# A change to a kernel

A Trainium2 kernel in raw Bass. Each change is traced through the code before it is run; then its result is given, and at the end why.

## The inputs

From the reference program:

~~~python
kernel_name = 'mk_decoder_preln_d1_seqx_r8_6f096d'
~~~

The reference program's inputs, by name, type and shape:

~~~text
x: float32 [4, 256, 256]
ctx_1024: float32 [4, 256, 128]
L0_attn_attn_norm_w: float32 [256]
L0_attn_ffn_norm_w: float32 [256]
L0_attn_qkv_w: float32 [768, 256]
L0_attn_o_w: float32 [256, 256]
L0_attn_ffn_up_w: float32 [1024, 256]
L0_attn_ffn_down_w: float32 [256, 512]
L0_xattn_Wq: float32 [128, 128]
L0_xattn_bq: float32 [128]
L0_xattn_Wk: float32 [128, 128]
L0_xattn_bk: float32 [128]
L0_ffn_w_gate: float32 [1024, 256]
L0_ffn_w_up: float32 [1024, 256]
L0_ffn_w_down: float32 [256, 1024]
~~~

## The kernel

This version passes the check below. Parts that the changes do not touch are left out, as marked.

~~~python
from contextlib import ExitStack
import numpy as np
import concourse.bass as bass
from concourse import mybir
F32 = mybir.dt.float32
BF16 = mybir.dt.bfloat16
I16 = mybir.dt.int16
ALU = mybir.AluOpType
ACT = mybir.ActivationFunctionType
AX = mybir.AxisListType
P = 128
B, S, H = 4, 256, 256
CTX = 128
TOK = B * S
TILES = TOK // P
HC = H // P
NH, HD, BT = 16, 16, 32
JB = P // BT
HALF = P // 2
ROPE = 4 * HD // 2
# ... lines 21 to 23 left out
FC = FF // P
# ... lines 25 to 30 left out
MASKED = -1e30
TERNARY = [("qkv", HC, 3 * H), ("o", HC, H), ("down", IC, H), ("gate", HC, FF), ("up", HC, FF), ("down2", FC, H)]
STAGE_SLOTS = 2
STAGE_COLS = 2048
R = 2
VR = 3
VW = 4
PIECES = 4
STAGES = {
# ... lines 40 to 45 left out
    "project_qkv": ("pe", 0.65, ["z_turned"], []),
    "rope": ("dve", 1.33, ["project_qkv"], [("rope_add", R)]),
    "v_out": ("act", 0.35, ["project_qkv"], [("v_write", VW)]),
    "rope_add": ("pool", 1.38, ["rope"], [("turn_qk", R)]),
# ... lines 50 to 59 stand in the diff
    "p_turned": ("act", 0.46, ["turn_p"], [("apply_p", R)]),
    "apply_p": ("pe", 0.55, ["p_turned", "spread_v"], []),
    "context": ("dve", 1.47, ["apply_p"], [("turn_c", R)]),
    "quant_c": ("act", 0.37, ["context"], []),
    "scale_c": ("pool", 0.24, ["context"], []),
# ... lines 65 to 67 left out
    "add_o": ("dve", 0.39, ["project_o", "scale_c", "centre1"], []),
    "square": ("act", 0.38, ["add_o"], []),
    "rstd2": ("pool", 1.5, ["square"], []),
    "turn_h": ("pe", 0.22, ["add_o"], []),
# ... lines 72 to 116 left out
    "butterfly": ("pool", 2.48, ["half_paired"], [("turn_q_1", R), ("turn_q_0", R)]),
# ... lines 118 to 122 left out
    "turn_q_1": ("pe", 0.2, ["quant_q_1"], []),
    "q_turned_0": ("act", 0.46, ["turn_q_0"], [("ffn_down2", R)]),
    "q_turned_1": ("act", 0.46, ["turn_q_1"], [("ffn_down2", R)]),
    "ffn_down2": ("pe", 0.87, ["q_turned_0", "q_turned_1"], []),
    "add_out": ("dve", 0.39, ["ffn_down2", "scale_q"], []),
    "store": ("sp", 0.7, ["add_out"], []),
}
FIRST_NEEDS = {"project_qkv": [("qkv_clip", 0), ("qkv_clip", 1)],
               "scale_c": [("weight_scale", 1)], "scale_a": [("weight_scale", 2)],
               "scale_f": [("weight_scale", 4)], "scale_q": [("weight_scale", 5)],
# ... lines 133 to 139 stand in the diff
EMPTIED_BY = {"turn_" + n: [n + "_turned"] for n in ("att", "z", "qk", "p", "c", "h", "a", "xln", "f")}
EMPTIED_BY |= {f"turn_q_{i}": [f"q_turned_{i}"] for i in range(2)}
EMPTIED_BY |= {"turn_x3": ["x3_paired"], "project_qkv": ["rope", "v_out"], "scores": ["shift", "shift"], "apply_p": ["context"], "project_o": ["add_o"],
               "ffn_gate": ["silu"], "ffn_value": ["gated"], "ffn_down": ["add_down"], "mix": ["add_mix"],
               "rotate": ["quant_f"],
               "gate_0": ["silu2_0"], "gate_1": ["silu2_1"], "up_0": ["gated2_0"], "up_1": ["up_copied"],
               "turn_u_0": ["u_copied"], "turn_u_1": ["u_paired"],
               "hadamard_0": ["half_copied"], "hadamard_1": ["half_paired"], "ffn_down2": ["add_out"],
               "weight_sum": ["weight_scale"], "context_qk": ["context_bias", "context_bias"],
               "energy": ["energy_sum"]}
LAST_EMPTIES = {readers[k]: (name, k) for name, readers in EMPTIED_BY.items() for k in range(len(readers))
                if readers[k] not in ("context", "gated", "weight_scale", "context_bias",
                                      "energy_sum")}
GROUPS = [(0, 1), (1, 4), (4, TILES)]
def group_of(t):
    return next(i for i, (first, after_last) in enumerate(GROUPS) if t < after_last)
TILE_RANK = [0, -30.75, 85.75, 67.25, -36.75, 71.25, 85.75, 54.75]
WEIGHT_RANK = [-4.5, 289.5, 5.5, 405, 133.5, 270]
CONTEXT_RANK = 14.5
# ... lines 159 to 165 stand in the diff
          "square3": -5.5, "rstd3": -2.5, "turn_xln": 19.5, "xln_turned": -20.5, "add_mix": 2,
          "turn_x3": -14, "x3_copied": 5.5, "x3_paired": -23.5, "rotate": -7, "square4": 2, "rstd4": -1.5,
          "largest_f": 9.5, "quant_f": 16.5, "scale_f": -10.5, "turn_f": 2.5, "gate_0": -33.5, "up_0": 215.5,
          "gate_1": -12.5, "up_1": -6.5, "silu2_0": 2, "silu2_1": 0.5, "gated2_0": 9.5, "up_copied": 2.5,
          "gated2_1": 1.5, "turn_u_0": -1, "turn_u_1": 9, "u_copied": -3, "u_paired": -1, "hadamard_0": -34,
          "hadamard_1": 22, "half_copied": 2.5, "half_paired": -35.5, "butterfly": 27.5, "largest_q": 3.5,
          "quant_q_0": 0.5, "quant_q_1": 27, "turn_q_0": -7.5, "turn_q_1": -22, "q_turned_1": 2,
          "ffn_down2": 413, "add_out": 23.5, "store": 11.5, "norm1": -20.5, "scale1": -0.5, "scale_z": -0.5}
FOLD_RANK = -25.5
SINGLE_RANK = {("stats1", 0): 41, ("stats1", 1): -1, ("stats1", 2): 35, ("stats1", 3): -3.5,
# ... lines 176 to 186 left out
               ("project_qkv", 7): -30, ("rope", 0): 129.5, ("rope", 2): -36, ("rope", 3): 18.5,
               ("rope", 4): 32.5, ("rope", 5): 25, ("rope", 6): -4, ("rope", 7): -0.5, ("v_out", 0): -6,
# ... lines 189 to 191 left out
               ("rope_add", 7): -90, ("v_write", 1): -101, ("v_write", 2): -3, ("v_write", 3): 6,
               ("v_write", 4): 3, ("v_write", 5): 110, ("v_write", 6): -20.5, ("v_write", 7): -17,
               ("spread_v", 1): 11.5, ("spread_v", 2): -54.5, ("spread_v", 3): -7.5, ("spread_v", 4): 7,
               ("spread_v", 5): -52, ("spread_v", 6): 45.5, ("spread_v", 7): -0.5, ("turn_qk", 1): -101.5,
# ... lines 196 to 204 stand in the diff
               ("exp", 2): -50, ("exp", 3): 0.5, ("exp", 4): -34, ("exp", 5): 1.5, ("exp", 7): 51,
               ("turn_p", 0): -50, ("turn_p", 1): 10.5, ("turn_p", 2): 33, ("turn_p", 3): 7,
               ("turn_p", 4): -57.5, ("turn_p", 6): 24.5, ("turn_p", 7): 14, ("p_turned", 0): -23,
               ("p_turned", 1): 68.5, ("p_turned", 2): 15, ("p_turned", 3): 7, ("p_turned", 4): 50.5,
               ("p_turned", 5): 45, ("p_turned", 6): -1.5, ("p_turned", 7): 65, ("apply_p", 0): -63,
               ("apply_p", 1): -10, ("apply_p", 2): -1.5, ("apply_p", 3): 8.5, ("apply_p", 4): -4.5,
               ("apply_p", 6): -2.5, ("apply_p", 7): 102.5, ("context", 0): -1, ("context", 1): -158,
               ("context", 2): -82, ("context", 3): -123, ("context", 5): 31, ("context", 6): -1,
               ("context", 7): -19.5, ("quant_c", 0): -12.5, ("quant_c", 1): -9, ("quant_c", 2): -67,
# ... lines 214 to 221 left out
               ("add_o", 0): 39, ("add_o", 1): -2, ("add_o", 3): 11.5, ("add_o", 4): -27, ("add_o", 5): -20,
               ("add_o", 6): -38, ("add_o", 7): 83, ("square", 0): 36, ("square", 3): -26, ("square", 4): -4.5,
# ... lines 224 to 314 left out
               ("turn_q_0", 6): 82, ("turn_q_0", 7): -19, ("turn_q_1", 1): -30.5, ("turn_q_1", 2): 4,
               ("turn_q_1", 3): -15, ("turn_q_1", 4): -70, ("turn_q_1", 5): -36.5, ("turn_q_1", 6): 11.5,
               ("turn_q_1", 7): -30.5, ("q_turned_0", 0): -0.5, ("q_turned_0", 1): 6, ("q_turned_0", 2): 3.5,
# ... lines 318 to 321 left out
               ("ffn_down2", 3): -19, ("ffn_down2", 4): -120, ("ffn_down2", 5): -34, ("ffn_down2", 6): 40.5,
               ("ffn_down2", 7): -14.5, ("add_out", 0): -0.5, ("add_out", 1): 5.5, ("add_out", 2): 6,
               ("add_out", 3): -41.5, ("add_out", 4): 2, ("add_out", 5): -74.5, ("add_out", 6): -15.5,
               ("add_out", 7): 29, ("store", 1): 1, ("store", 2): 91, ("store", 3): 54, ("store", 4): -29.5,
# ... lines 326 to 332 stand in the diff
               ("weight_out", 0): -26, ("weight_abs", 2): -48, ("weight_sum", 2): 17,
               ("weight_scale", 2): -147.5, ("weight_round", 1): -72, ("weight_out", 1): -53.5,
               ("weight_abs", 3): 48.5, ("weight_sum", 3): -3, ("weight_scale", 3): 2.5,
# ... lines 336 to 351 left out
               ("turn_att", 7): -82, ("att_turned", 7): -50}
TABLE_LOAD = 1.3
TABLE_RANK = 613.0
# ... lines 355 to 361 stand in the diff
def graph():
    nodes = {}
    for k, (name, (engine, cost, needs, readers)) in enumerate(STAGES.items()):
        if name in EMPTIED_BY:
# ... lines 366 to 372 stand in the diff
    for t in range(TILES):
        i = group_of(t)
        nodes["stats1", t][2].append(("loaded", f"tokens{i}"))
        nodes["centre1", t][2].append(("rstd1", i))
        nodes["quant_z", t][2].append(("scale1", i))
        nodes["rope", t][2].append(("scale_z", i))
        nodes["v_out", t][2].append(("scale_z", i))
        nodes["mix", t][2].extend(("att_turned", 2 * (t // 2) + i) for i in range(2))
    for i, (first, after_last) in enumerate(GROUPS):
# ... lines 382 to 386 left out
                              rank + URGENT.get("scale1", 0))
        nodes["scale_z", i] = ("pool", 0.26, [("scale1", i), ("weight_scale", 0)],
                               rank + URGENT.get("scale_z", 0))
# ... lines 390 to 401 stand in the diff
    for c in range(HC):
        nodes["qkv_round", c] = ("dve", 0.45, [("weight_scale", 0)], WEIGHT_RANK[0])
# ... lines 404 to 410 stand in the diff
        nodes["weight_abs", i] = ("act", 0.22 + (0.83 * n if i else 0.65), free, rank)
        nodes["weight_sum", i] = ("pe", 0.2, [("weight_abs", i)] + ([] if i else [("qkv_abs", 0)]), rank)
        nodes["weight_scale", i] = ("dve", 0.33, [("weight_sum", i)], rank)
# ... lines 414 to 416 left out
    for i in range(2):
        nodes["context_qk", i] = ("pe", 2.1, [("loaded", "context")], CONTEXT_RANK)
# ... lines 419 to 429 left out
        engine, cost, after, rank = nodes[node]
        nodes[node] = (engine, cost, after, rank + earlier)
    return nodes
def plan():
    nodes = graph()
# ... lines 435 to 439 left out
    waiting = {e: {name: 0 for name, _ in nodes if nodes[name, 0][0] == e} for e in order}
    table = None
    now = 0.0
    while any(waiting.values()):
        for e in order:
# ... lines 445 to 447 left out
            for node in waiting[e].items():
                _, _, after, rank = nodes[node]
# ... lines 450 to 479 left out
def build(nc, x_in, qkv_w, o_w, down_w, gate_w, upper_w, down2_w, first_in, context_in, rope_in, mask_in, up_in,
          had_in, v_scratch, x_out):
    with ExitStack() as stack:
        def sb(name, shape, dt=F32):
            return stack.enter_context(nc.sbuf_tensor(name, shape, dt))
        def sem(name):
            return stack.enter_context(nc.semaphore(name))
        first = sb("first", [P, H + P + P // 2 + NH // 4])
        norm1w, ident, own_head = first[:, 0:H], first[:, H:H + P], first[:, H + P + P // 2:]
# ... lines 489 to 493 left out
        mask = sb("mask", [P, NH // 2 * BT], BF16)
        up_tables = sb("up_tables", [P, HC + HC * 2 * INTER])
        norm2w, upw = up_tables[:, 0:HC], up_tables[:, HC:].rearrange("p (c m) -> p c m", c=HC)
        had_tables = sb("had_tables", [P, P + HC * P])
        had, had256 = had_tables[:, 0:P], had_tables[:, P:].rearrange("p (c m) -> p c m", c=HC)
# ... lines 499 to 501 left out
        wv = [w[:, :].rearrange("p (c m) -> p c m", c=c) for w, (_, c, m) in zip(ternary, TERNARY)]
# ... lines 503 to 508 left out
        attT = sb("attT", [P, B, HC, S])
        attm = sb("attm", [P, 3, 2 * B])
        xs = sb("xs", [P, TILES, H])
        xhat = sb("xhat", [P, TILES, H])
        z = sb("z", [P, TILES, H])
        zT = sb("zT", [P, TILES, HC, P], BF16)
        rc = sb("rc", [P, R, 2 * H])
        rs = sb("rs", [P, R, 2 * H])
# ... lines 517 to 523 stand in the diff
        ctx = sb("ctx", [P, R, H])
        cT = sb("cT", [P, R, HC, P], BF16)
        junk = sb("junk", [P, H], BF16)
        junk3 = sb("junk3", [P, H], BF16)
        junk4 = sb("junk4", [P, H], BF16)
        hT = sb("hT", [P, R, HC, P])
        ga = sb("ga", [P, R, INTER])
        aT = sb("aT", [P, R, IC, P], BF16)
        xT = sb("xT", [P, R, HC, P])
        xc = sb("xc", [P, R, P])
        x4T = sb("x4T", [P, R, HC, P])
        fq = sb("fq", [P, R, H])
        fT = sb("fT", [P, R, HC, P], BF16)
# ... lines 537 to 543 left out
        bn = sb("bn", [P, TILES, 6])
        mv = sb("mv", [P, TILES, 2])
        sc = sb("sc", [P, TILES, 48])
        heads = sb("heads", [P, R, 2, NH])
        banks = stack.enter_context(nc.psum_tensor("banks", [P, BANKS, 512], F32))
        x_loaded = [sem(f"x_loaded{t}") for t in range(len(GROUPS))]
        weight_loaded = [sem(f"weight_loaded{i}") for i in range(len(TERNARY))]
        first_loaded, context_loaded, rope_loaded = sem("first_loaded"), sem("context_loaded"), sem("rope_loaded")
# ... lines 552 to 558 stand in the diff
        names += ["norm1", "rstd1", "scale1", "scale_z", "turn_att"]
        done = {n: sem("done_" + n) for n in names}
        weight_added, weight_total, weight_scaled = sem("weight_added"), sem("weight_total"), sem("weight_scaled")
        weight_rounded, weight_integer = sem("weight_rounded"), sem("weight_integer")
        context_product = sem("context_product")
        energy_ready, energy_largest = sem("energy_ready"), sem("energy_largest")
# ... lines 565 to 571 stand in the diff
        def qkv_chunk(buffer, c):
            return buffer[:, c * qkv_part:(c + 1) * qkv_part]
        def raw_weight(i):
            _, c, m = TERNARY[i]
            if i in (3, 4):
                late = uT[:, :, :, :].rearrange("p r c m -> p (r c m)") if i == 3 else gu[:, :, :].rearrange("p r f -> p (r f)")
# ... lines 578 to 585 stand in the diff
            return banks[:, TAKEN[name, t, k][0], :]
        def half_scores(t, r):
            return place("scores", t, r)[:, 0:2 * P]
        def free_of(name, t, k=0):
            i, before = TAKEN[name, t, k]
            return bank_free[i], before
        def ended(stage, t):
            if stage not in LAST_EMPTIES:
                return done[stage], t + 1
            name, k = LAST_EMPTIES[stage]
            free, before = free_of(name, t, k)
            return free, before + 1
        block = stack.enter_context(nc.Block())
        @block.sync
        def _(sp):
            def load(dst, src, s):
                sp.dma_start(dst, src).then_inc(s, 16)
            def load_weight(i, src):
                load(raw_weight(i).rearrange("p (c m) -> p c m", c=TERNARY[i][1]), src.rearrange("(c p) m -> p c m", p=P),
                     weight_loaded[i])
            def load_tokens(first, last):
                load(xs[:, first:last, :], x_in[first * P:last * P, :].rearrange("(t p) m -> p t m", p=P),
# ... lines 608 to 619 left out
            def fetch(i):
                w = 3 + i // PIECES
                if w == 5:
                    sp.wait_ge(qkv_integer, HC)
                src = (gate_w, upper_w, down2_w)[w - 3].rearrange("(c p) m -> p c m", p=P)
                per = TERNARY[w][1] * TERNARY[w][2] // PIECES
                first_of = i % PIECES * per
# ... lines 627 to 630 left out
                sp.dma_start(dst[:, c:c + n, cols], src[:, c:c + n, cols]).then_inc(weight_loaded[w], 16)
            def v_write(t):
                sp.wait_ge(*ended("v_out", t))
                if t == 0:
                    sp.wait_ge(vs_set, 1)
                sp.dma_start(v_scratch[t * P:(t + 1) * P, :],
                             vs[:, t % VW].rearrange("p h g d -> p (h g d)")).then_inc(v_written[t % VW], 16)
# ... lines 638 to 644 stand in the diff
                for h4 in range(4):
# ... lines 646 to 666 stand in the diff
        @block.gpsimd
        def _(pool):
            steps = [0]
            def step(ins):
                steps[0] += 1
                ins.then_inc(pool_step, 1)
                pool.wait_ge(pool_step, steps[0])
            g = nc.gpsimd
            g.memset(ones[:, :], 1.0).then_inc(consts_set, 1)
            g.memset(vs[:, :, :, :, HD:HD + 1], 1.0).then_inc(vs_set, 1)
# ... lines 677 to 684 stand in the diff
                half, both, tmp = (sc[:, first:after_last, k] for k in (40, 3, 42))
                step(g.tensor_scalar(tmp, mv[:, first:after_last, 1], 1.0 + EPS, EPS * EPS, ALU.mult, ALU.add))
                g.tensor_tensor(both, tmp, half, ALU.pow).then_inc(done["norm1"], 1)
            def rstd1(i):
                first, after_last = GROUPS[i]
                half, rstd, shift, tmp = (sc[:, first:after_last, k] for k in (40, 0, 12, 43))
                step(g.tensor_scalar(tmp, mv[:, first:after_last, 1], EPS, 1.0, ALU.add, ALU.mult))
                step(g.tensor_tensor(rstd, tmp, half, ALU.pow))
                step(g.tensor_tensor(shift, mv[:, first:after_last, 0], rstd, ALU.mult))
                g.tensor_scalar(shift, shift, -1.0, 1.0, ALU.mult, ALU.mult).then_inc(done["rstd1"], 1)
            def scale_z(i):
# ... lines 696 to 699 left out
                g.tensor_scalar(sc[:, first:after_last, 6], sc[:, first:after_last, 20], wscale[:, 0:1], 1.0 / QMAX,
                                ALU.mult, ALU.mult).then_inc(done["scale_z"], 1)
# ... lines 702 to 707 left out
            def energy_norm(i):
                free, before = free_of("energy", i)
                pool.wait_ge(free, before + 1)
                g.tensor_scalar(att[:, i % 2, :], att[:, i % 2, :], attm[:, 2, i:i + 1], -1.0 / S,
                                ALU.mult, ALU.add).then_inc(attention_ready, 1)
            def fold(_):
                pool.wait_ge(up_loaded, 16)
                for c in range(HC):
                    last = g.tensor_scalar(upw[:, c, :], upw[:, c, :], norm2w[:, c:c + 1], 1.0, ALU.mult, ALU.mult)
                    last.then_inc(up_ready, 1)
# ... lines 718 to 729 left out
            def dequant(t, at, out, w, stage, unit=1.0):
                pool.wait_ge(*ended(stage, t))
# ... lines 732 to 735 left out
            def scale_c(t):
                dequant(t, 22, 7, 1, "context").then_inc(done["scale_c"], 1)
# ... lines 738 to 744 left out
            def gated2_1(t):
                pool.wait_ge(*ended("silu2_1", t))
                pool.wait_ge(*ended("up_copied", t))
                u = gu[:, t % R, 512:]
                g.tensor_tensor(u, u, upc[:, t % R, :], ALU.mult).then_inc(done["gated2_1"], 1)
            def butterfly(t):
                if t == TILES - 1:
                    pool.wait_ge(last_half_summed, 1)
                else:
                    pool.wait_ge(*ended("half_paired", t))
                if t == TILES - 1:
                    pool.wait_ge(done["turn_z"], FF // H)
                elif t >= R:
                    pool.wait_ge(done["turn_q_0"], t - R + 1)
                    pool.wait_ge(done["turn_q_1"], t - R + 1)
# ... lines 760 to 764 left out
            def rope_add(t):
                pool.wait_ge(*ended("rope", t))
                if t >= R:
                    pool.wait_ge(done["turn_qk"], t - R + 1)
# ... lines 769 to 786 left out
            run = {"weight_round": weight_round, "scale_z": scale_z, "scale_c": scale_c,
# ... lines 788 to 794 left out
        def _(act):
# ... lines 796 to 804 left out
            def weight_abs(i):
                _, c, m = TERNARY[i]
                n = c * m if i else m
                act.wait_ge(weight_loaded[i], 16 if i < 3 else 16 * PIECES)
# ... lines 809 to 819 left out
            def context_bias(i):
                act.wait_ge(context_product, i + 1)
                for k in range(2):
                    a.activation(qkx[:, i, k * 512:(k + 1) * 512], place("context_qk", i, k), ACT.Identity,
                                 bias=bqk[:, i:i + 1]).then_inc(free_of("context_qk", i, k)[0], 1)
# ... lines 825 to 830 left out
            def att_turned(i):
                turned("att", i, attT[:, i // 2, :, (i % 2) * P:(i % 2 + 1) * P], None)
            def turned(name, t, out, before, integers=False):
                made = "turn_" + name
                act.wait_ge(done[made], t + 1)
                if before and t >= R:
                    act.wait_ge(done[before], t - R + 1)
                if integers:
                    src = place(made, t).bitcast(I16)[:, 0:out.shape[1] * P].rearrange("p (c m) -> p c m", m=P)
                    ins = a.activation(out, src, ACT.Copy, bias=-float(WORD))
                else:
                    src = place(made, t)[:, 0:out.shape[1] * P].rearrange("p (c m) -> p c m", m=P)
                    ins = a.copy(out, src)
                ins.then_inc(free_of(made, t)[0], 1)
            def z_turned(t):
                turned("z", t, zT[:, t], None, True)
            def v_out(t):
                act.wait_ge(done["project_qkv"], t + 1)
                act.wait_ge(done["scale_z"], group_of(t) + 1)
                if t >= VW:
                    act.wait_ge(v_written[t % VW], 16 * (t // VW))
                a.activation(vs[:, t % VW, :, :, 0:HD],
# ... lines 853 to 861 stand in the diff
                a.activation(p, p, ACT.Exp, scale=HD ** -0.5).then_inc(done["exp"], 1)
            def p_turned(t):
                turned("p", t, pT[:, t % R], "apply_p")
            def c_turned(t):
                turned("c", t, cT[:, t % R], "project_o", True)
            def square(t):
                act.wait_ge(*ended("add_o", t))
# ... lines 869 to 871 left out
            def square3(t):
                act.wait_ge(*ended("add_down", t))
                if t:
                    act.wait_ge(done["square3"], t)
                a.activation(junk3[:, :], xs[:, t, :], ACT.Square, scale=-float(H), bias=sc[:, t, 13:14],
                             accum_out=sc[:, t, 15:16]).then_inc(done["square3"], 1)
            def square4(t):
                act.wait_ge(done["rotate"], t + 1)
                if t:
                    act.wait_ge(done["square4"], t)
                a.activation(junk4[:, :], place("rotate", t)[:, 0:H], ACT.Square,
# ... lines 883 to 885 left out
            def silu(t):
# ... lines 887 to 890 left out
                a.activation(ga[:, t % R, :], place("ffn_gate", t), ACT.Silu,
                             scale=sc[:, t, 4:5]).then_inc(free_of("ffn_gate", t)[0], 1)
# ... lines 893 to 896 left out
            def quant_c(t):
                quantise(t, 22, ctx[:, t % R, :], "context").then_inc(done["quant_c"], 1)
            def quant_f(t):
                if t >= R:
                    act.wait_ge(done["turn_f"], t - R + 1)
                quantise(t, 26, place("rotate", t)[:, 0:H], "largest_f",
                         fq[:, t % R, :]).then_inc(free_of("rotate", t)[0], 1)
# ... lines 904 to 913 left out
            def x3_copied(t):
                act.wait_ge(done["turn_x3"], t + 1)
                if t >= R:
                    act.wait_ge(*ended("x3_paired", t - R))
                a.copy(xc[:, t % R, :], place("turn_x3", t)[:, 0:P]).then_inc(done["x3_copied"], 1)
            def f_turned(t):
                turned("f", t, fT[:, t % R], "up_1", True)
            def silu2(t, n):
# ... lines 922 to 925 left out
                a.activation(gu[:, t % R, 512 * n:512 * (n + 1)], place(f"gate_{n}", t), ACT.Silu,
                             scale=sc[:, t, 10:11]).then_inc(free_of(f"gate_{n}", t)[0], 1)
            def up_copied(t):
# ... lines 929 to 931 left out
                a.activation(upc[:, t % R, :], place("up_1", t), ACT.Copy,
                             scale=sc[:, t, 11:12]).then_inc(free_of("up_1", t)[0], 1)
            def copied(made, t, out, before):
                act.wait_ge(done[made], t + 1)
                if t >= R:
                    act.wait_ge(*ended(before, t - R))
                a.copy(out, place(made, t)).then_inc(free_of(made, t)[0], 1)
# ... lines 939 to 946 left out
            run = {"weight_abs": weight_abs, "weight_out": weight_out, "qkv_out": qkv_out,
# ... lines 948 to 959 left out
        def _(pe):
# ... lines 961 to 966 left out
            def turn_tile(name, t, src, chunks, after):
                pe.wait_ge(*ended(after, t))
                out = claim(name, t)
                for c in range(chunks):
                    last = nc.tensor.transpose(out[:, c * P:(c + 1) * P], src[:, c * P:(c + 1) * P], ident)
                last.then_inc(done[name], 1)
            def turn_integers(name, t, src, chunks, after):
                pe.wait_ge(*ended(after, t))
                out = claim(name, t).bitcast(BF16)
                words = src.bitcast(BF16).rearrange("p (m two) -> p two m", two=2)[:, 0]
                for c in range(chunks):
                    last = nc.tensor.transpose(out[:, c * P:(c + 1) * P], words[:, c * P:(c + 1) * P], identb)
                last.then_inc(done[name], 1)
            def product(out, left, right, chunks):
                for c in range(chunks):
                    last = m(out, left[:, c, :], right[:, c, :], start=(c == 0), stop=(c == chunks - 1))
# ... lines 983 to 990 left out
            def context_qk(i):
                pe.wait_ge(context_loaded, 16)
                for n in range(2):
                    last = m(claim("context_qk", i, n), wqkT[:, i * CTX:(i + 1) * CTX],
                             ctxT[:, n * 512:(n + 1) * 512], start=True, stop=True)
                last.then_inc(context_product, 1)
# ... lines 997 to 1005 left out
            def turn_att(i):
                pe.wait_ge(attention_ready, i + 1)
                out = claim("turn_att", i)
                for c in range(HC):
                    last = nc.tensor.transpose(out[:, c * P:(c + 1) * P], att[:, i % 2, c * P:(c + 1) * P], ident)
                last.then_inc(done["turn_att"], 1)
            def turn_z(t):
                if t == 0:
                    pe.wait_ge(first_loaded, 16)
                turn_integers("turn_z", t, z[:, t, :], HC, "quant_z")
            def project_qkv(t):
                pe.wait_ge(*ended("z_turned", t))
                if t == 0:
                    pe.wait_ge(qkv_ready, HC)
                left = zT[:, t]
                product(claim("project_qkv", t, 0), left, w_qkv[:, :, 0:2 * H], HC)
                product(claim("project_qkv", t, 1)[:, 0:H], left, w_qkv[:, :, 2 * H:3 * H],
                        HC).then_inc(done["project_qkv"], 1)
            def turn_qk(t):
                turn_tile("turn_qk", t, rot[:, t % R, :], 4, "rope_add")
# ... lines 1026 to 1035 stand in the diff
                for r, j in parts:
                    m(half_scores(t, r)[BT * j:BT * (j + 1), :], identb[HALF * r:HALF * (r + 1), HALF * r:HALF * r + BT],
                      mask[HALF * r:HALF * (r + 1), :], start=True, stop=False, skip_group_check=True,
                      tile_position=(HALF * r, BT * j))
# ... lines 1040 to 1046 stand in the diff
            def turn_p(t):
                turn_tile("turn_p", t, pr[:, t % R].rearrange("p h k -> p (h k)"), 4, "exp")
            def apply_p(t):
                pe.wait_ge(*ended("p_turned", t))
                pe.wait_ge(v_spread[t % VR], 64 * (t // VR + 1))
                out = claim("apply_p", t)
                W = HD + 1
                for g in range(4):
                    by_half = 2 * (g % 2) + g // 2
                    for j in range(JB):
                        last = m(out[BT * j:BT * (j + 1), 4 * W * g:4 * W * (g + 1)],
                                 pT[:, t % R, by_half, BT * j:BT * (j + 1)], vd[:, t % VR, j, :, W * g:W * (g + 1)],
                                 start=True, stop=True, tile_position=(0, BT * j))
                last.then_inc(done["apply_p"], 1)
            def turn_c(t):
                turn_integers("turn_c", t, ctx[:, t % R, :], HC, "quant_c")
            def project_o(t):
                pe.wait_ge(*ended("c_turned", t))
                if t == 0:
                    pe.wait_ge(weight_integer, 1)
                product(claim("project_o", t)[:, 0:H], cT[:, t % R], w_o, HC).then_inc(done["project_o"], 1)
            def turn_h(t):
                turn_tile("turn_h", t, xhat[:, t, :], HC, "add_o")
            def ffn_up(name, t, n):
                pe.wait_ge(*ended("h_turned", t))
                if t == 0:
                    pe.wait_ge(up_ready, HC)
                product(claim(name, t), hT[:, t % R], upw[:, :, n * INTER:(n + 1) * INTER], HC).then_inc(done[name], 1)
            def turn_a(t):
                turn_integers("turn_a", t, ga[:, t % R, :], IC, "quant_a")
            def ffn_down(t):
                pe.wait_ge(*ended("a_turned", t))
# ... lines 1079 to 1083 left out
            def mix(t):
                b = t // HC
                pe.wait_ge(*ended("xln_turned", t))
                for i in (2 * b, 2 * b + 1):
                    pe.wait_ge(*ended("att_turned", i))
                product(claim("mix", t)[:, 0:H], xT[:, t % R], attT[:, b], HC).then_inc(done["mix"], 1)
            def turn_x3(t):
                turn_tile("turn_x3", t, xs[:, t, :], HC, "add_mix")
            def rotate(t):
                pe.wait_ge(*ended("x3_paired", t))
# ... lines 1094 to 1096 left out
                for c in range(HC):
                    last = m(out[:, c * P:(c + 1) * P], x4T[:, t % R, c, :], had256[:, c, :], start=True, stop=True)
                last.then_inc(done["rotate"], 1)
            def turn_f(t):
                turn_integers("turn_f", t, fq[:, t % R, :], HC, "quant_f")
            def gate_up(name, t, weights, n):
                pe.wait_ge(*ended("f_turned", t))
                if t == 0:
                    pe.wait_ge(weight_integer, 4)
                product(claim(name, t), fT[:, t % R], weights[:, :, 512 * n:512 * (n + 1)],
                        HC).then_inc(done[name], 1)
            def turn_u(t, n):
                turn_tile(f"turn_u_{n}", t, gu[:, t % R, 512 * n:512 * (n + 1)], 4, f"gated2_{n}")
            def hadamard(t, n):
                pe.wait_ge(*ended("u_paired", t))
                out = claim(f"hadamard_{n}", t)
                for c, chunk in enumerate((2 * n, 2 * n + 1, 2 * n + 4, 2 * n + 5)):
                    last = m(out[:, c * P:(c + 1) * P], uT[:, t % R, chunk, :], had, start=True, stop=True)
                last.then_inc(done[f"hadamard_{n}"], 1)
            def turn_q(t, n):
                turn_integers(f"turn_q_{n}", t, rotated(t)[:, 512 * n:512 * (n + 1)], 4, f"quant_q_{n}")
            def ffn_down2(t):
                pe.wait_ge(*ended("q_turned_0", t))
# ... lines 1120 to 1122 left out
                for c in range(FC):
                    if c == FC // 2:
                        pe.wait_ge(*ended("q_turned_1", t))
                    by_bits = 4 * (c // 2 % 2) + 2 * (c // 4) + c % 2
                    last = m(out, qT[:, t % R, c, :], w_down2[:, by_bits, :], start=(c == 0), stop=(c == FC - 1))
                last.then_inc(done["ffn_down2"], 1)
            run = {"weight_sum": weight_sum, "context_qk": context_qk, "energy": energy, "turn_att": turn_att,
# ... lines 1130 to 1141 left out
            pe.wait_ge(consts_set, 1)
# ... lines 1143 to 1147 left out
        def _(dve):
# ... lines 1149 to 1154 left out
            def empties(name, t, ins, k=0):
                ins.then_inc(free_of(name, t, k)[0], 1)
# ... lines 1157 to 1160 left out
            def weight_scale(i):
                _, c, m = TERNARY[i]
# ... lines 1163 to 1171 left out
            def qkv_round(c):
                raw = qkv_chunk(staging[:, 0], c)
                v.tensor_scalar(raw, raw, winv[:, 0:1], ROUND, ALU.mult, ALU.add).then_inc(qkv_rounded, 1)
# ... lines 1175 to 1208 left out
            def scale1(i):
# ... lines 1210 to 1213 left out
                step(v.tensor_tensor(largest, largest, both, ALU.mult))
                step(v.tensor_scalar(largest, largest, QMIN, None, ALU.max))
                step(v.reciprocal(inverse, largest))
                v.scalar_tensor_tensor(inverse, inverse, QMAX, both, ALU.mult, ALU.mult).then_inc(done["scale1"], 1)
            def rope(t):
                qk = place("project_qkv", t, 0).rearrange("p (g d) -> p g d", d=ROPE)
                dve.wait_ge(done["project_qkv"], t + 1)
                dve.wait_ge(done["scale_z"], group_of(t) + 1)
# ... lines 1222 to 1224 left out
                    dve.wait_ge(done["rope_add"], t - R + 1)
                def times(out, table):
                    return v.scalar_tensor_tensor(out[:, t % R, :].rearrange("p (g d) -> p g d", d=ROPE), qk,
                                                  sc[:, t, 6:7], table[:, t % 2, :].unsqueeze(1).broadcast_to(
# ... lines 1229 to 1239 stand in the diff
                    dve.wait_ge(done["turn_p"], t - R + 1)
                s = [half_scores(t, r).rearrange("p (h k) -> p h k", k=BT) for r in range(2)]
                largest = heads[:, t % R, 0, :].rearrange("p (r h) -> p r h", r=2)
                out = pr[:, t % R].rearrange("p (r h) k -> p r h k", r=2)
# ... lines 1244 to 1246 left out
                for r in range(2):
                    dve.wait_ge(dve_step, steps[0] - 1 + r)
                    empties("scores", t, v.tensor_tensor(out[:, r], s[r],
                                                           largest[:, r].unsqueeze(2).broadcast_to([P, NH // 2, BT]),
                                                           ALU.subtract), r)
            def context(t):
# ... lines 1253 to 1256 left out
                sums = place("apply_p", t)[:, 0:NH * (HD + 1)].rearrange("p (h d) -> p h d", d=HD + 1)
# ... lines 1258 to 1261 left out
                quant_scale(t, 22, c).then_inc(done["context"], 1)
            def add_o(t):
# ... lines 1264 to 1267 left out
            def gated(t):
                dve.wait_ge(*ended("silu", t))
# ... lines 1270 to 1285 left out
            def largest_f(t):
                dve.wait_ge(done["rotate"], t + 1)
                dve.wait_ge(done["rstd4"], t + 1)
                factored_quant_scale(t, 26, place("rotate", t)[:, 0:H], 2, 2).then_inc(done["largest_f"], 1)
            def gated2_0(t):
                dve.wait_ge(*ended("silu2_0", t))
# ... lines 1292 to 1298 left out
            def x3_paired(t):
                dve.wait_ge(done["x3_copied"], t + 1)
                if t >= R:
                    dve.wait_ge(done["rotate"], t - R + 1)
# ... lines 1303 to 1305 left out
            def u_paired(t):
                dve.wait_ge(*ended("u_copied", t))
# ... lines 1308 to 1311 left out
            def half_paired(t):
                dve.wait_ge(*ended("half_copied", t))
# ... lines 1314 to 1322 left out
                copy, product = hc[:, t % R, :], place("hadamard_1", t)
                v.tensor_tensor(ha[:, t % R, 0:FF // 2], copy, product, ALU.add).then_inc(last_half_summed, 1)
# ... lines 1325 to 1334 left out
            def last_q_turned_1(t):
                dve.wait_ge(done["turn_q_1"], t + 1)
                dve.wait_ge(done["ffn_down2"], t - R + 1)
                src = place("turn_q_1", t).bitcast(I16)[:, 0:4 * P].rearrange("p (c m) -> p c m", m=P)
                empties("turn_q_1", t, v.tensor_scalar(qT[:, t % R, 4:8, :], src, -float(WORD), None, ALU.add))
            def add_out(t):
                if t == TILES - 2:
                    last_q_turned_1(TILES - 1)
                dve.wait_ge(done["ffn_down2"], t + 1)
                dve.wait_ge(done["scale_q"], t + 1)
                empties("ffn_down2", t, v.scalar_tensor_tensor(
                    xs[:, t, :], place("ffn_down2", t)[:, 0:H], sc[:, t, 9:10], xs[:, t, :], ALU.mult, ALU.add))
# ... lines 1347 to 1353 stand in the diff
            for name, t in ORDER["dve"]:
                run[name](t)
def layouts(x, ctx_1024, L0_attn_attn_norm_w, L0_attn_ffn_norm_w, L0_attn_qkv_w, L0_attn_o_w, L0_attn_ffn_up_w,
            L0_attn_ffn_down_w, L0_xattn_Wq, L0_xattn_bq, L0_xattn_Wk, L0_xattn_bk, L0_ffn_w_gate, L0_ffn_w_up,
            L0_ffn_w_down):
    qk = L0_attn_qkv_w[:2 * H].reshape(2, NH // 4, 4, 2, HD // 2, H).transpose(3, 0, 1, 4, 2, 5).reshape(2 * H, H)
    val = L0_attn_qkv_w[2 * H:].reshape(NH // 4, 4, HD, H).transpose(1, 0, 2, 3).reshape(H, H)
    qkv = np.concatenate([qk, val]).T
# ... lines 1362 to 1367 left out
    later = np.arange(BT)[None, :] > (np.arange(P) % BT)[:, None]
    mask = np.tile(np.where(later, MASKED, 0.0), (1, NH // 2))
    had = np.ones((1, 1))
    sizes = {}
    while had.shape[0] < P:
        had = np.block([[had, had], [had, -had]])
        sizes[had.shape[0]] = had
# ... lines 1375 to 1392 left out
def kernel(**inputs):
# ... lines 1394 to 1397 left out
    for name, a in layouts(**{k: np.asarray(v) for k, v in inputs.items()}):
        a = np.ascontiguousarray(a)
        arrays[f"in_{name}"] = a
        args.append(nc.dram_tensor(f"in_{name}", a.shape, mybir.dt.from_np(a.dtype), kind="ExternalInput").ap())
# ... lines 1402 to 1406 left out
~~~

## The check

Each version is built for the chip and then run in the instruction-level simulator with its race detector on. The run must end, and the outputs must be finite and agree with the reference within bounds. A version can fail by a data race, a semaphore race, a deadlock, NaN or inf, wrong values, a read of memory that it has not written, or a refusal by the build. The simulator fills memory that was never written with NaN and refuses most reads of bytes that still belong to an earlier tile. The race detector takes semaphore waits and drains, with what follows from them, as order. Queue order serves between TensorE's matmuls and transposes, except in the row-tile case below; on another engine it does not order a compute instruction's write after an earlier compute instruction's read, whatever the distance. It also counts as data races, when nothing orders them, two engines on one PSUM bank and 32-partition quadrant, reads included; two matmuls from different row tiles of one tiling mode into one bank and quadrant; and two Pool instructions in which different Q7 cores both read or both write the same 16 partitions, the cores being counted from each operand's start partition. A wait on an engine's compute instruction covers its earlier compute instructions. Most reads of SBUF or PSUM bytes last written under another tensor's name are refused, padding included.

## Change 1, to the kernel above

~~~diff
--- before.py
+++ after.py
@@ -50,10 +50,8 @@
     "v_write": ("sp", 0.8, ["v_out"], []),
     "spread_v": ("sp", 2.4, ["v_write"], [("apply_p", VR)]),
     "turn_qk": ("pe", 0.44, ["rope_add"], []),
-    "qk_turned": ("act", 0.46, ["turn_qk"], [("scores", R), ("spread_k", R)]),
-    "mask_k": ("dve", 1.8, ["qk_turned"], []),
-    "spread_k": ("sp", 2.65, ["qk_turned"], [("scores", R)]),
-    "scores": ("pe", 0.58, ["spread_k"], []),
+    "qk_turned": ("act", 1.5, ["turn_qk"], [("scores", R)]),
+    "scores": ("pe", 0.58, ["qk_turned"], []),
     "shift": ("dve", 1.33, ["scores"], [("turn_p", R)]),
     "exp": ("act", 0.5, ["shift"], []),
     "turn_p": ("pe", 0.44, ["exp"], []),
@@ -133,7 +131,7 @@
                "project_o": [("weight_out", 0)], "ffn_down": [("weight_out", 1)],
                "gate_0": [("weight_out", 3)], "ffn_down2": [("weight_out", 4)], "ffn_gate": [("fold", 0)],
                "weigh1": [("loaded", "first")], "turn_z": [("loaded", "first")], "rope": [("loaded", "rope")],
-               "scores": [("loaded", "mask"), ("mask_k", 0)], "spread_v": [("clear", 0)], "rotate": [("loaded", "had")],
+               "scores": [("loaded", "mask")], "spread_v": [("clear", 0)], "rotate": [("loaded", "had")],
                "half_paired": [("weight_out", 4)]}
 WARM_UP = 14
 BANKS = 8
@@ -159,7 +157,7 @@
 ENERGY_RANK = [-28, -16.5, -2, 5, -12.5, 7.5, 9, -48]
 URGENT = {"stats1": 63.5, "weigh1": 87.5, "centre1": 39.5, "quant_z": -5.5, "turn_z": -1.5,
           "z_turned": -14.5, "project_qkv": 41, "rope": 1.5, "v_out": -0.5, "rope_add": 1.5, "v_write": -6,
-          "spread_v": 23.5, "mask_k": -5, "spread_k": 4.5, "scores": 71.5, "exp": 21, "turn_p": 1.5,
+          "spread_v": 23.5, "scores": 71.5, "exp": 21, "turn_p": 1.5,
           "p_turned": 157, "apply_p": 10, "quant_c": -1.5, "turn_c": 0.5, "project_o": -133, "square": -12,
           "rstd2": 8, "turn_h": -9.5, "h_turned": -7.5, "ffn_gate": 201.5, "ffn_value": 166.5, "silu": -6,
           "quant_a": -1.5, "scale_a": 60, "turn_a": -0.5, "a_turned": -47, "ffn_down": -17.5,
@@ -196,9 +194,8 @@
                ("turn_qk", 2): 29, ("turn_qk", 3): 1, ("turn_qk", 4): 93, ("turn_qk", 5): -4,
                ("turn_qk", 6): -137, ("turn_qk", 7): 1.5, ("qk_turned", 0): -38, ("qk_turned", 1): 14,
                ("qk_turned", 2): 0.5, ("qk_turned", 3): 84.5, ("qk_turned", 4): -48.5, ("qk_turned", 5): 19.5,
-               ("qk_turned", 6): 118, ("qk_turned", 7): 37.5, ("mask_k", 0): -3, ("spread_k", 0): -78,
-               ("spread_k", 1): -23, ("spread_k", 2): -12, ("spread_k", 3): -63.5, ("spread_k", 4): -4,
-               ("spread_k", 5): -98, ("spread_k", 6): 6.5, ("spread_k", 7): -42.5, ("scores", 0): -57.5,
+               ("qk_turned", 6): 118, ("qk_turned", 7): 37.5,
+               ("scores", 0): -57.5,
                ("scores", 1): 32.5, ("scores", 2): 2.5, ("scores", 3): 57, ("scores", 4): 44.5,
                ("shift", 0): -2, ("shift", 1): 60.5, ("shift", 2): -0.5, ("shift", 3): -109.5,
                ("shift", 5): 3.5, ("shift", 6): 1, ("shift", 7): -5.5, ("exp", 0): -93, ("exp", 1): -45.5,
@@ -326,7 +323,7 @@
                ("store", 5): 8, ("store", 6): -23, ("norm1", 0): 26.5, ("rstd1", 0): 7.5, ("scale1", 0): 37.5,
                ("scale_z", 0): -36.5, ("norm1", 1): -62, ("rstd1", 1): -10.5, ("scale1", 1): -79,
                ("scale_z", 1): 15.5, ("norm1", 2): 28, ("rstd1", 2): -139, ("scale1", 2): 14.5,
-               ("scale_z", 2): -68.5, ("clear", 0): 25.5, ("clear", 2): 15.5, ("clear", 3): -11,
+               ("scale_z", 2): -68.5, ("clear", 0): 25.5, ("clear", 2): 15.5,
                ("fold", 0): -42.5, ("qkv_abs", 0): 68, ("qkv_round", 0): 1, ("qkv_clip", 0): 54,
                ("qkv_out", 1): -58.5, ("qkv_clip", 1): -55.5, ("weight_scale", 0): 53.5,
                ("weight_abs", 1): 165.5, ("weight_sum", 1): -1, ("weight_round", 0): -51.5,
@@ -355,7 +352,7 @@
 def table_of(name):
     return "exp" if name in ("exp", "energy_exp") else "silu" if name.startswith("silu") else None
 LATENCY = {"fetch": 2.8, "sp": 2.2, "act": 0.17, "pe": 0.24, "dve": 0.13, "pool": 0.12}
-CLEAR_RANK = [4.5, 23, 0, 0]
+CLEAR_RANK = [4.5, 23, 0]
 FREE_AT = {"pool": 1.0, "dve": 1.5, "pe": 5.5, "act": 3.0}
 LOADED = {"tokens0": 3.0, "weight_qkv": 4.2, "qkv_rest": 5.9, "first": 5.4, "tokens1": 6.5, "rope": 7.5, "context": 8.8,
           "tokens2": 10.3, "weight_o": 11.2, "mask": 11.5, "weight_down": 13.2, "up": 16.0, "had": 16.6}
@@ -366,7 +363,7 @@
             last = set(EMPTIED_BY[name])
             readers = readers + [x for s in last.union(*(STAGES[l][2] for l in last)) - {name}
                                  if name in STAGES[s][2] or s in last for x in STAGES[s][3]]
-        for t in range(TILES) if name != "mask_k" else (0,):
+        for t in range(TILES):
             after = [(s, t) for s in needs] + [(s, t - n) for s, n in readers if t >= n]
             after += FIRST_NEEDS.get(name, []) if t == 0 else []
             nodes[name, t] = (engine, cost, after, TILE_RANK[t] + k + URGENT.get(name, 0))
@@ -390,12 +387,11 @@
     last = TILES - 1
     nodes["half_paired", last] = ("dve", 2.4) + nodes["half_paired", last][2:]
     nodes["butterfly", last] = ("pool", 0.1, [("half_paired", last)], nodes["butterfly", last][3])
+    nodes["add_out", last - 1][2].append(("turn_q_1", last))
     nodes["q_turned_1", last] = ("act", 0.01) + nodes["q_turned_1", last][2:]
-    nodes["spread_k", 0] = ("sp", 0.01, [("qk_turned", 0)], nodes["spread_k", 0][3])
-    nodes["spread_k", 1][2].append(("clear", 2))
     nodes["spread_v", 1][2].append(("clear", 1))
-    nodes["spread_v", 2][2].append(("clear", 3))
-    for i, spent in enumerate((0.95, 0.95, 0.95, 0.95)):
+    nodes["spread_v", 2][2].append(("clear", 2))
+    for i, spent in enumerate((0.95, 0.95, 0.95)):
         nodes["clear", i] = ("pool", spent, [], CLEAR_RANK[i])
     nodes["fold", 0] = ("pool", 2.25, [("loaded", "up")], FOLD_RANK)
     nodes["qkv_abs", 0] = ("dve", 0.85, [("loaded", "qkv_rest")], WEIGHT_RANK[0])
@@ -404,7 +400,7 @@
         nodes["qkv_out", c] = ("act", 0.70, [("qkv_round", c)], WEIGHT_RANK[0])
         nodes["qkv_clip", c] = ("dve", 0.30, [("qkv_out", c)], WEIGHT_RANK[0])
     for i in range(3 * PIECES):
-        nodes["fetch", i] = ("sp", 0.4, [("spread_k", 1 + i // 2)], WEIGHT_RANK[3 + i // PIECES])
+        nodes["fetch", i] = ("sp", 0.4, [("spread_v", i // 2)], WEIGHT_RANK[3 + i // PIECES])
     for i, (_, c, m) in enumerate(TERNARY):
         rank, n = WEIGHT_RANK[i], c * m / 1000
         free = [("loaded", f"weight_{TERNARY[i][0]}")] if i < 3 else [("fetch", PIECES * (i - 2) - 1)]
@@ -517,7 +513,7 @@
         rot = sb("rot", [P, R, 2 * H])
         vs = sb("vs", [P, VW, 4, NH // 4, HD + 1])
         vd = sb("vd", [P, VR, JB, 4, NH // 4 * (HD + 1)])
-        qkT = sb("qkT", [P, R, 4, P])
+        qhT = sb("qhT", [P, R, HC, P])
         kd = sb("kd", [P, R, HC, NH // 4, P])
         pr = sb("pr", [P, R, NH, BT])
         pT = sb("pT", [P, R, 4, P])
@@ -552,7 +548,7 @@
         mask_loaded, up_loaded, had_loaded = sem("mask_loaded"), sem("up_loaded"), sem("had_loaded")
         qkv_rest_loaded, qkv_rest_added, qkv_rounded = sem("qkv_rest_loaded"), sem("qkv_rest_added"), sem("qkv_rounded")
         qkv_integer, qkv_ready, up_ready = sem("qkv_integer"), sem("qkv_ready"), sem("up_ready")
-        consts_set, vs_set, cleared = sem("consts_set"), sem("vs_set"), [sem(f"cleared{i}") for i in range(4)]
+        consts_set, vs_set, cleared = sem("consts_set"), sem("vs_set"), [sem(f"cleared{i}") for i in range(VR)]
         bank_free = [sem(f"bank_free{i}") for i in range(BANKS)]
         dve_step, act_step, pool_step = sem("dve_step"), sem("act_step"), sem("pool_step")
         names = [n for n in STAGES if STAGES[n][0] != "sp" and n not in LAST_EMPTIES]
@@ -565,7 +561,6 @@
         energy_powers, attention_ready = sem("energy_powers"), sem("attention_ready")
         v_written = [sem(f"v_written{i}") for i in range(VW)]
         v_spread = [sem(f"v_spread{i}") for i in range(VR)]
-        k_spread = [sem(f"k_spread{i}") for i in range(R)]
         stored = sem("stored")
         last_half_summed = sem("last_half_summed")
         qkv_part = TERNARY[0][2]
@@ -578,8 +573,6 @@
                 return late[:, 0:c * m]
             at = TERNARY[1][1] * TERNARY[1][2] if i == 2 else 0
             return staging[:, 1 if i in (1, 2) else 0, at:at + c * m]
-        def k_count(t):
-            return 16 * NH // 4 * (t // R + (1 if t % R else 0))
         def rotated(t):
             return z[:, 0:FF // H, :].rearrange("p t h -> p (t h)") if t == TILES - 1 else hb[:, t % R, :]
         def place(name, t, k=0):
@@ -638,7 +631,7 @@
             def spread_v(t):
                 sp.wait_ge(v_written[t % VW], 16 * (t // VW + 1))
                 if t < VR:
-                    sp.wait_ge(cleared[(0, 1, 3)[t]], 1)
+                    sp.wait_ge(cleared[t], 1)
                 if t >= VR:
                     sp.wait_ge(done["apply_p"], t - VR + 1)
                 w = NH // 4 * (HD + 1)
@@ -646,21 +639,10 @@
                     sp.dma_start(vd[BT * h4:BT * (h4 + 1), t % VR, :, h4, :],
                                  v_scratch[t * P:(t + 1) * P, w * h4:w * (h4 + 1)].rearrange(
                                      "(j k) m -> k j m", j=JB)).then_inc(v_spread[t % VR], 16)
-            def spread_k(t):
-                if t == 0:
-                    return
-                sp.wait_ge(*ended("qk_turned", t))
-                if t == 1:
-                    sp.wait_ge(cleared[2], 1)
-                if t >= R:
-                    sp.wait_ge(done["scores"], t - R + 1)
-                for h in range(NH // 4):
-                    sp.dma_start(kd[h::NH // 4, t % R, :, h, :],
-                                 qkT[h::NH // 4, t % R, 2:4, :]).then_inc(k_spread[t % R], 16)
             def store(t):
                 sp.wait_ge(*ended("add_out", t))
                 sp.dma_start(x_out[t * P:(t + 1) * P, :], xs[:, t, :]).then_inc(stored, 16)
-            run = {"fetch": fetch, "v_write": v_write, "spread_v": spread_v, "spread_k": spread_k, "store": store}
+            run = {"fetch": fetch, "v_write": v_write, "spread_v": spread_v, "store": store}
             for name, t in ORDER["sp"]:
                 run[name](t)
             sp.wait_ge(stored, 16 * TILES)
@@ -677,8 +659,7 @@
             g.memset(sc[:, :, 40:41], -0.5).then_inc(consts_set, 1)
             pool.wait_ge(consts_set, 2)
             def clear(i):
-                out = kd[:, 1] if i == 2 else vd[:, (0, 1, None, 2)[i]]
-                g.memset(out, 0.0).then_inc(cleared[i], 1)
+                g.memset(vd[:, i], 0.0).then_inc(cleared[i], 1)
             def norm1(i):
                 first, after_last = GROUPS[i]
                 pool.wait_ge(done["stats1"], after_last)
@@ -853,9 +834,14 @@
                              place("project_qkv", t, 1)[:, 0:H].rearrange("p (h g d) -> p h g d", h=4, d=HD), ACT.Copy,
                              scale=sc[:, t, 6:7]).then_inc(free_of("project_qkv", t, 1)[0], 1)
             def qk_turned(t):
-                if t > R:
-                    act.wait_ge(k_spread[t % R], k_count(t - R))
-                turned("qk", t, qkT[:, t % R], "scores")
+                act.wait_ge(done["turn_qk"], t + 1)
+                if t >= R:
+                    act.wait_ge(done["scores"], t - R + 1)
+                src = place("turn_qk", t).rearrange("p (c m) -> p c m", m=P)
+                a.copy(qhT[:, t % R], src[:, 0:2, :])
+                for h in range(NH // 4):
+                    last = a.activation(kd[:, t % R, :, h, :], src[:, 2:4, :], ACT.Copy, scale=own_head[:, h:h + 1])
+                last.then_inc(free_of("turn_qk", t)[0], 1)
             def exp(t):
                 act.wait_ge(*ended("shift", t))
                 p = pr[:, t % R]
@@ -1026,10 +1012,7 @@
             def scores(t):
                 pe.wait_ge(*ended("qk_turned", t))
                 if t == 0:
-                    pe.wait_ge(done["mask_k"], NH // 4)
                     pe.wait_ge(mask_loaded, 16)
-                else:
-                    pe.wait_ge(k_spread[t % R], k_count(t))
                 claim("scores", t, 0)
                 claim("scores", t, 1)
                 parts = [(r, j) for j in range(JB) for r in range(2)]
@@ -1040,7 +1023,7 @@
                 for c in range(HC):
                     for r, j in parts:
                         last = m(half_scores(t, r)[BT * j:BT * (j + 1), c * P:(c + 1) * P],
-                                 qkT[HALF * r:HALF * (r + 1), t % R, c, BT * j:BT * (j + 1)],
+                                 qhT[HALF * r:HALF * (r + 1), t % R, c, BT * j:BT * (j + 1)],
                                  kd[HALF * r:HALF * (r + 1), t % R, c, :, BT * j:BT * (j + 1)], start=False,
                                  stop=(c == HC - 1), skip_group_check=True, tile_position=(HALF * r, BT * j))
                 last.then_inc(done["scores"], 1)
@@ -1229,11 +1212,6 @@
                                                       [P, NH, ROPE]), ALU.mult, ALU.mult)
                 times(rc, cos)
                 empties("project_qkv", t, times(rs, sin))
-            def mask_k(_):
-                dve.wait_ge(*ended("qk_turned", 0))
-                for h in range(NH // 4):
-                    v.tensor_scalar(kd[:, 0, :, h, :], qkT[:, 0, 2:4, :], own_head[:, h:h + 1], None,
-                                    ALU.mult).then_inc(done["mask_k"], 1)
             def shift(t):
                 dve.wait_ge(done["scores"], t + 1)
                 if t >= R:
@@ -1347,7 +1325,7 @@
             run = {"weight_scale": weight_scale, "qkv_abs": qkv_abs,
                    "qkv_round": qkv_round, "qkv_clip": qkv_clip, "weigh1": weigh1, "scale1": scale1,
                    "energy_max": energy_max, "energy_sum": energy_sum, "stats1": stats1,
-                   "rope": rope, "mask_k": mask_k, "shift": shift, "context": context, "add_o": add_o,
+                   "rope": rope, "shift": shift, "context": context, "add_o": add_o,
                    "gated": gated, "add_down": add_down, "add_mix": add_mix, "largest_f": largest_f,
                    "gated2_0": gated2_0,
                    "x3_paired": x3_paired, "u_paired": u_paired, "half_paired": half_paired, "largest_q": largest_q, "add_out": add_out}
~~~

### Trace

1. The diff, hunk by hunk.
- STAGES: `mask_k` and `spread_k` go. `qk_turned` costs 1.5 and keeps the reader `("scores", R)`, and `scores` needs `qk_turned`.
- FIRST_NEEDS, URGENT, SINGLE_RANK: entries of the removed stages and `("clear", 3)` go.
- CLEAR_RANK: three entries.
- `graph`: `for t in range(TILES)` for all stages, an edge from `add_out(6)` to `turn_q_1(7)`, and `spread_v(2)` after `clear(2)`. `fetch(i)` comes after `spread_v(i // 2)`.
- SBUF: `qkT [P,2,4,128]` becomes `qhT [P,2,2,128]`.
- Semaphores: `cleared` has VR = 3 members, `k_spread` goes, and `k_count` goes.
- SP: `spread_v` waits `cleared[t]`, and `spread_k` goes.
- Pool: `clear(i)` zeroes `vd[:, i]` only.
- ACT: `qk_turned` writes `qhT` and all of `kd`.
- PE: `scores` drops two waits and reads `qhT`.
- DVE: `mask_k` goes.

2. Shapes in `qk_turned`. `place("turn_qk", t)` is one bank of 512 fp32, and `src` is [128,4,128]. The copy takes `src[:, 0:2, :]`, [128,2,128], into `qhT[:, t % R]`, also [128,2,128]. Each h takes `src[:, 2:4, :]` into `kd[:, t % R, :, h, :]`, with `kd` being [P,2,2,4,128], hence [128,2,128]. ScalarE may read PSUM and write SBUF, and dim 0 alone carries partitions. The `scale=own_head[:, h:h + 1]` is a [128,1] fp32 operand, the form that `v_out` uses with `sc[:, t, 6:7]`. The Trainium skill (ScalarE: Activation LUTs) states that scale may be a per-partition pointer and that copy sits in every table set. The operands are legal.

3. Does ACT read `own_head` before its load has landed? `own_head` is `first[:, H + P + P // 2:]`, width NH//4 = 4. ACT has no printed wait on `first_loaded` here. It waits `done["turn_qk"]` for t + 1. PE's `turn_z(0)` waits `first_loaded` for 16, and `turn_qk(0)` depends on `rope_add(0)`, `rope(0)`, `project_qkv(0)` and `turn_z(0)`. The increment of `turn_qk(0)` therefore follows that load by chain, which closes the question.

4. Are the values the same? Before, slot 0 at tile 0 was `qkT[:, 0, 2:4, :] * own_head[:, h]`. Later tiles placed partitions h::4 of head h over a standing zero or the tile-0 product. Those two agree only if `own_head` column h is 1 on p % 4 == h and 0 elsewhere. The new activation computes the tile-0 form for every tile, with bias 0. Partitions outside the head get value times 0, which is 0 for finite keys. Each tile rewrites the whole of `kd[:, t % R]`, so the removed memset of `kd[:, 1]` is no longer needed. For t = 1 all four h write slot 1 before any read.

5. RAW from ACT to PE. The copy and the first three activations carry no increment. The fourth does `last.then_inc(free_of("turn_qk", t)[0], 1)`. `scores` waits `ended("qk_turned", t)`, which LAST_EMPTIES maps to that bank's semaphore at `before + 1`. A wait on an engine's compute instruction covers its earlier compute instructions, and the skill calls the ACT queue strict FIFO. One increment per bank use is kept, so the bank counts in TAKEN still match. The bank is released only after the fifth read, so the next claim cannot collide with one of the reads.

6. WAR on slots. For t = 0 and 1 there is no wait and no earlier reader. For t = 2, ACT waits `done["scores"]` for 1, which is `scores(0)`, slot 0. For t = 7 it waits for 6, `scores(5)`, slot 1. `scores` increments on its last matmul, and the matmuls complete in order. Both `qhT` and `kd` are covered. The ACT rewrite of the slot over its own earlier write is ordered through the same wait.

7. `scores` indexing: c in range(2) with `qhT[..., c, BT*j:...]` is within HC = 2. The moving operand `kd[64 rows, slot, c, :, 32 columns]` is 4×32 = 128 columns, matching `c * P:(c + 1) * P`. The row tiles r = 0 and 1 write separate banks, `place("scores", t, r)`. The mask wait at t = 0 stays. No bank conflict arises.

8. Clears. `clear(0..2)` zeroes `vd[:, 0..2]` and raises `cleared[0..2]` by 1. `spread_v(0)`, `(1)` and `(2)` wait on their own slot. From t = 3, `spread_v` waits `apply_p(t - 3)`. No reference to `cleared[3]` remains in the printed lines. PE sees the zeros through `v_spread`, 64 per use, following SP's wait.

9. What did the removed SP waits carry? `v_write(t)` waits `ended("v_out", t)`, `spread_v` waits `v_written`, and `store` waits `ended("add_out", t)`, each naming its own producer. `fetch` for w = 5 writes `staging[:, 0]` after `qkv_integer` reaches HC. It also stands after `spread_v(4)`, whose `v_written` comes from `v_out(4)`, hence after `project_qkv(0)` with its `qkv_ready` wait. Fetches 0 to 7 fill `uT` and `gu`, whose tile writers come after the weights. Lines 627 to 630 are left out and unchanged.

10. What did the removed DVE and PE waits carry? `mask_k(0)` made DVE wait for ACT's `qk_turned(0)`. `rope` still has `rope_add` for `rc` and `rs`, and `shift` has `turn_p` for `pr`. PE's `done["mask_k"]` guarded `kd`, now covered by step 5, and through `scores(0)` also ACT's rewrite of `qkT` slot 0 after `mask_k`'s read, which is gone with `mask_k`.

11. Can the new order deadlock? The runtime wait on `scores(t - R)` is in the plan through `("scores", R)`. Because `turn_qk` is in EMPTIED_BY, that reader is added to `turn_qk` too, so the bank is not taken before its reader can run. The new `add_out(6)` edge mirrors `last_q_turned_1(7)`, which waits `turn_q_1(7)` inside `add_out(6)`. Does tile 7's chain need `add_out(6)`? `turn_q_1(7)` needs `quant_q_1(7)`, then the butterfly, then `half_paired`, and `ffn_down2(5)`. None is `add_out(6)`, which holds one of eight banks meanwhile. There is no cycle. `fetch(11)` needs `spread_v(5)`, which needs `apply_p(2)`. The tile-0 weight consumers (gate, down2) lie beyond that, and `apply_p(2)` does not depend on them by slot. Bank choice lies in omitted lines of `plan`.

12. Leftovers: the printed rank tables hold no `mask_k`, `spread_k` or `("clear", 3)`, which would fail at `nodes[node]`. SBUF shrinks by 2 KiB per partition. `done` is built from STAGES and no printed line reads `done["mask_k"]`.

13. Forecast: no fault follows from the printed lines. The riskiest new access is ACT's rewrite of `kd[:, t % R]` under PE's reads, closed by `act.wait_ge(done["scores"], t - R + 1)`. The read of `own_head` comes next, closed by the `first_loaded` wait in `turn_z(0)`. What remains is the reordered schedule's bank choice. A pass is expected.

Verdict before the run: it passes the check (chance of passing: 88 in 100).

### Result

The version passed the check.

## Why change 1 passed

A near version deadlocked:

~~~text
DeadlockException: Deadlock detected!
simulate(): machine quiescent with 6 timeline(s) still parked — deadlock:
  Core 0: ACT waits for DVE, DVE waits for PE, PE waits for ACT.
  Core 0: ACT is stuck at I-1249 (Activation, kernel.py:880): done_largest_q (Sem186) is 7 and must be >= 8. DVE I-3633 (Reciprocal, kernel.py:1172) would add 1, but comes 13 instructions after I-3613, where DVE is stuck.
  Core 0: DVE is stuck at I-3613 (EventSemaphore, just before kernel.py:1316): done_turn_q_1 (Sem191) is 7 and must be >= 8. PE I-2833 (Matmult, kernel.py:963) would add 1, but comes 9 instructions after I-2823, where PE is stuck.
[cut]
~~~

From that version to this one:

~~~diff
--- before.py
+++ after.py
@@ -388,4 +388,5 @@
     nodes["half_paired", last] = ("dve", 2.4) + nodes["half_paired", last][2:]
     nodes["butterfly", last] = ("pool", 0.1, [("half_paired", last)], nodes["butterfly", last][3])
+    nodes["add_out", last - 1][2].append(("turn_q_1", last))
     nodes["q_turned_1", last] = ("act", 0.01) + nodes["q_turned_1", last][2:]
     nodes["spread_v", 1][2].append(("clear", 1))
~~~

The easiest place to break was the DVE queue at the tail. `add_out(6)` calls `last_q_turned_1(7)`, which runs `dve.wait_ge(done["turn_q_1"], t + 1)`, that is 8. PE's `turn_q_1(7)` first waits for `quant_q_1`, whose Pool work needs `largest_q(7)`, and that runs on DVE. So DVE must issue `largest_q(7)` before `add_out(6)`. The dependence hidden inside `add_out` is declared to the planner by `nodes["add_out", last - 1][2].append(("turn_q_1", last))`, with `last` = 7, which forces that order through the graph.

The near version lacks exactly this line. Its message shows the cycle: DVE is parked at I-3613 on `done_turn_q_1`, 7 of 8. ACT I-1249 is parked on `done_largest_q`, 7 of 8. The Reciprocal I-3633 that would add the last 1 comes 13 instructions after I-3613 on DVE. PE at I-2823 waits for ACT.

The deciding rule is from code and message: an engine's queue runs in order, so the planner can be relied on to avoid a deadlock only if every wait inside a stage on another engine's planned work is an edge in `graph`, follows from its edges, or is covered by the bank choice in `plan`. The kernel before change 1 lacked the edge and passed. Likely its ranks happened to place `largest_q(7)` first; that order is not printed. The new key path is also closed: `qk_turned` waits `done["scores"]` before it rewrites `kd[:, t % R]`, and `scores` waits on its last activation.

On a chip. No chip run of this version is shown, and a pass in the simulator leaves that open.

The trace in hindsight. The forecast was right. Step 11 decided it: it matched the new edge with `last_q_turned_1(7)` and found no cycle in the graph. It left out `largest_q(7)`, the DVE stage that must precede `add_out(6)`, so the danger of the edge's absence was not named. The counts in steps 6, 8, 9 and 12 recompute: `scores` waits of 1 and 6, 64 per spread, `spread_v(4)`, and 4096 to 2048 bytes for the renamed tensor. Step 9 on who fills `uT` and `gu` later, and step 11 on the bank choice, rested on left-out lines. The pass settles both doubts for this schedule in the simulator only.

To carry over. When a change alters ranks or stages of a planned multi-engine kernel, compare each wait inside a stage body, nested helpers included, with the planner's edges. A missing edge can pass under one order and deadlock under the next.
